# A change to a kernel

A Trainium2 kernel in raw Bass. Each change is traced through the code before it is run; then its result is given, and at the end why.

## The kernel

This version passes the check below. Parts that the changes do not touch are left out, as marked.

~~~python
from contextlib import ExitStack
import concourse.bass as bass
from concourse import mybir
F32 = mybir.dt.float32
BF16 = mybir.dt.bfloat16
F32R = mybir.dt.float32r
ALU = mybir.AluOpType
ACT = mybir.ActivationFunctionType
AX = mybir.AxisListType
P = 128
D = 256
FT = D // P
H = 16
HD = D // H
SLOT = 32
HG = H // 4
LN_EPS = 1e-5
RMS_EPS = 1.1920929e-07
NEG = -1e30
CYCLES = 3
LN_EXP_SET = 6
Q, K, V, R = range(4)
def build(nc, a, out):
    B, _, KT, NP = a["x"].shape
# ... lines 25 to 30 stand in the diff
    G1, G2 = a["gc_w1"].shape[1], a["gc_w2"].shape[1]
    N2 = 2 * T
    h1_dram = nc.dram_tensor("h1_scratch", (B, T, D), F32, kind="Internal").ap()
    ctx = ExitStack()
    with ctx:
        def sb(name, shape, dt=F32):
            return ctx.enter_context(nc.sbuf_tensor(name, shape, dt))
        def sem(name):
            return ctx.enter_context(nc.semaphore(name))
        ps = ctx.enter_context(nc.psum_tensor("ps", [P, 8, 512], F32))
        w_tok = sb("w_tok", [P, KT, D])
# ... lines 42 to 52 stand in the diff
        wuqT = sb("wuqT", [DL, HD])
        wdkv = sb("wdkv", [P, 2, HD])
        wukvT = sb("wukvT", [P, 2, 2 * HD])
        wqr = sb("wqr", [NR, HD])
        wkr = sb("wkr", [NR, HD])
        woT = sb("woT", [HD, HD])
        a_v = sb("a_v", [HD, HD])
        small = sb("small", [HD, 4, HD])
# ... lines 61 to 81 left out
        xb = sb("xb", [P, 2, KT, T])
# ... lines 83 to 86 left out
        ve = sb("ve", [P, 2, 1])
        rstd = sb("rstd", [P, 2, 1])
        hn = sb("hn", [P, 2, D])
        hnT = sb("hnT", [P, FT, T])
        qkv = sb("qkv", [P, 2, 2, 4, H, SLOT])
        sq = sb("sq", [P, 2, 2, H, HD])
# ... lines 93 to 105 stand in the diff
        hl = sb("hl", [P, 2, 2, 2, D])
        hk = sb("hk", [P, 2, 2, 2, D])
        st2 = sb("st2", [P, 2, 4, 6])
        mv2 = sb("mv2", [P, 2, 4, 2])
        ve2 = sb("ve2", [P, 2, 4])
        rstd2 = sb("rstd2", [P, 2, 4])
        hn2 = sb("hn2", [P, 2, 4, D])
        X = sb("X", [P, 2, FT, N2])
# ... lines 114 to 117 left out
        alpha = sb("alpha", [P, 2, 2])
        a1 = sb("a1", [P, 2, F1 // P, N2])
        a2 = sb("a2", [F2, 2, N2])
        a3 = sb("a3", [F3, 2, N2])
        th = sb("th", [P, 2, N2])
        cs = sb("cs", [P, 2, N2])
# ... lines 124 to 130 stand in the diff
        s_cp = sem("pool_constants")
        s_cv = sem("dve_constants")
        s_pw = sem("weight_products_ready")
        s_pwc = sem("weight_products_copied")
        x_loaded = [sem("x_loaded0"), sem("x_loaded1")]
        h1_stored = [sem("h1_stored0"), sem("h1_stored1")]
        tok_done = sem("tok_done")
        h_ready = sem("h_ready")
# ... lines 139 to 144 left out
        hnT_ready = sem("hnT_ready")
        qkv_done = sem("qkv_done")
        qkv_ready = sem("qkv_ready")
        sq_ready = sem("sq_ready")
        ss_ready = sem("ss_ready")
        ls_ready = sem("log_ready")
# ... lines 151 to 156 stand in the diff
        kT_ready = sem("kT_ready")
# ... lines 158 to 164 stand in the diff
        pv_done = sem("pv_done")
        ctx0_ready = sem("ctx0_ready")
        ctx1_ready = sem("ctx1_ready")
        ctx_transposed = sem("ctx_transposed")
        rden_done = sem("rden_done")
        att_ready = sem("att_ready")
# ... lines 171 to 181 left out
        cs_ready, u_ready = two("cs_ready"), two("u_ready")
        u1_ready, xd_ready, xp_ready = two("u1_ready"), two("x_dve"), two("x_pool")
        y_done, y_ready = two("y_transposed"), two("y_ready")
        block = ctx.enter_context(nc.Block())
        small_w = [
            (w_tok[:], a["w_tok"]),
# ... lines 188 to 193 stand in the diff
            (cn_w2[:], a["cn_w2"].rearrange("(t p) m -> p t m", p=P)),
            (cn_w3[:], a["cn_w3"]), (cn_w4[:], a["cn_w4"]),
            (cn_b1[:], a["cn_b1"]),
            (cn_b2[:], a["cn_b2"].rearrange("(p o) -> p o", o=1)),
            (cn_b3[:], a["cn_b3"].rearrange("(p o) -> p o", o=1)),
            (cn_b4[:, 0:1], a["cn_b4"].partition_broadcast(P)),
            (gc_w1[:], a["gc_w1"].rearrange("(t p) m -> p t m", p=P)),
            (gc_w2[:], a["gc_w2"]), (gc_w3[:], a["gc_w3"]),
            (gc_b1[:], a["gc_b1"].rearrange("(p o) -> p o", o=1)),
            (gc_b2[:], a["gc_b2"].rearrange("(p o) -> p o", o=1)),
# ... lines 204 to 212 stand in the diff
            with eng.Fori(0, B // 2 - 1) as i:
                step(i * 2 + 2, 0, True, True)
                step(i * 2 + 3, 1, True, True)
            step(B, 0, False, True)
        def later(m, n):
            return not isinstance(m, int) or m >= n
        @block.sync
# ... lines 220 to 228 stand in the diff
                sp.dma_start(xb[:, par, :, 1:T], a["x"][m]).then_inc(x_loaded[par], 16)
            def store_h1(m, par):
                sp.wait_ge(h1_ready, m * 2 + 1)
                sp.dma_start(h1_dram[m, 0:P, :], h1[:, par, 0, :]).then_inc(h1_stored[par], 16)
                sp.wait_ge(h1_ready, m * 2 + 2)
# ... lines 234 to 239 stand in the diff
            with sp.Fori(0, B // 2 - 1) as i:
                for par in range(2):
                    sp.wait_ge(tok_done, i * 4 + 2 * par + 2)
                    load_x(i * 2 + 2 + par, par)
                    store_h1(i * 2 + par, par)
            store_h1(B - 2, 0)
            store_h1(B - 1, 1)
            for par in range(2):
                sp.wait_ge(h1_stored[par], 16 * B)
            def load2(dst, i, c, s):
                for t in range(2):
                    src = h1_dram[:, t * P:t * P + TS[t], :].rearrange("(g n) p d -> g p n d", n=2)
                    sp.dma_start(dst[0:TS[t], c, t, :, :], src[i * 2 + c]).then_inc(s[c], 16)
# ... lines 253 to 255 left out
            def store_out(i, c):
                for t in range(2):
                    sp.wait_ge(y_ready[c], i * 2 + t + 1)
                    dst = out[:, t * P:t * P + TS[t], :].rearrange("(g n) p d -> g p n d", n=2)
                    sp.dma_start(dst[i * 2 + c], hk[0:TS[t], c, t, :, :]).then_inc(out_stored[c], 16)
            if B > 4:
                with sp.Fori(0, B // 4 - 1) as i:
                    for c in range(2):
                        sp.wait_ge(hn2_ready[c], i * 4 + 4)
                        load2(hl, i + 1, c, hl_loaded)
                    for c in range(2):
                        store_out(i, c)
                        sp.wait_ge(out_stored[c], i * 32 + 32)
# ... lines 269 to 271 left out
            for c in range(2):
                sp.wait_ge(out_stored[c], 32 * (B // 4))
        @block.gpsimd
        def _(pool):
            g = nc.gpsimd
            g.memset(ident[:], 0.0).then_inc(s_cp, 1)
            g.memset(mask0[:], 0.0).then_inc(s_cp, 1)
            g.memset(mask1[:], 0.0).then_inc(s_cp, 1)
            g.memset(sign[:], 1.0).then_inc(s_cp, 1)
            g.memset(power[:], -0.5).then_inc(s_cp, 1)
            g.memset(rms_eps[:], RMS_EPS).then_inc(s_cp, 1)
            pool.wait_ge(s_cp, 6)
            g.affine_select(out=ident[:], in_=ident[:], compare_op=ALU.not_equal, fill=1.0, base=0,
                            pattern=[[-1, P]], channel_multiplier=1).then_inc(s_cp, 1)
# ... lines 286 to 292 stand in the diff
                pool.wait_ge(semaphore, value).then_inc(pool_waits, 1)
            def norm(m, t):
                M = TS[t]
                n = m * 2 + t + 1
                wait(mv_ready, n)
                g.tensor_scalar(ve[:M, t, :], mv[:M, t, 1:2], LN_EPS, None, ALU.add).then_inc(ve_done, 1)
                pool.wait_ge(ve_done, n)
                g.tensor_tensor(rstd[:M, t, :], ve[:M, t, :], power[:M, 0:1], ALU.pow).then_inc(rstd_done, 1)
            def k_sum(m, par, t):
                M = TS[t]
                n = m * 2 + t + 1
                pool.wait_ge(qk_normed, n)
                k = qkv[:M, par, t, K, :, 0:HD]
                wk = wk_row[:M, :].rearrange("p (o d) -> p o d", o=1).to_broadcast([M, H, HD])
# ... lines 307 to 312 stand in the diff
                g.affine_select(out=v, in_=v, compare_op=ALU.is_ge, fill=0.0, base=0,
                                pattern=[[0, HG], [1, P]], channel_multiplier=-1).then_inc(m_done, 1)
                wait(e_done, m * 12 + 3 * i + 3)
                v = p1[:T1, i, :, :]
                g.affine_select(out=v, in_=v, compare_op=ALU.is_ge, fill=0.0, base=0,
                                pattern=[[0, HG], [1, T1]], channel_multiplier=-1).then_inc(m_done, 1)
            def residual(m, par):
                for t in range(2):
                    M = TS[t]
                    pool.wait_ge(att_ready, m * 2 + t + 1)
                    if later(m, 2):
                        pool.wait_ge(h1_stored[par], m * 16 - 16 * par)
                    g.tensor_tensor(h1[:M, par, t, :], h[:M, par, t, :], att[:M, t, :], ALU.add)\
                     .then_inc(h1_ready, 1)
            def step(n, par, new, old):
                if new:
                    norm(n, 0)
                    norm(n, 1)
                if old:
                    select(n - 1, 0)
                    select(n - 1, 1)
                if new:
                    k_sum(n, par, 0)
                if old:
# ... lines 337 to 345 stand in the diff
                for t in range(2):
                    M = TS[t]
                    wait(mv2_ready[c], i * 4 + 2 * t + 2)
                    g.tensor_scalar(ve2[:M, c, 2 * t:2 * t + 2], mv2[:M, c, 2 * t:2 * t + 2, 1], LN_EPS, None,
                                    ALU.add).then_inc(ve2_done[c], 1)
                    pool.wait_ge(ve2_done[c], i * 2 + t + 1)
# ... lines 352 to 354 left out
                    for n in range(2):
                        k = 2 * t + n
                        g.tensor_scalar(hn2[:M, c, k, :], hl[:M, c, t, n, :], mv2[:M, c, k, 0:1],
                                        rstd2[:M, c, k:k + 1], ALU.subtract, ALU.mult)\
                         .then_inc(hn2_ready[c], 1)
            def update_x1(i, c, cyc):
# ... lines 361 to 364 left out
                g.tensor_tensor(X[:, c, 1, :], X[:, c, 1, :], u1[:, c, :], ALU.subtract)\
# ... lines 366 to 375 left out
        def _(act):
            s = nc.scalar
            def copy(o, i_):
                return s.activation(o, i_, ACT.Copy)
            def exps(m, i):
# ... lines 381 to 390 stand in the diff
                a, b = t * P, t * P + TS[t]
                copy(hnT[:, :, a:b], ps[:, W[1 - t], 0:N2].rearrange("p (f n) -> p f n", f=FT)[:, :, a:b])\
                    .then_inc(hnT_ready, 1)
            def qkv_copy(m, par, t, f):
                M = TS[t]
                bank = ps[:M, WQ[t][f], :].rearrange("p (s h d) -> p s h d", s=4, d=HD)
                act.wait_ge(qkv_done, m * 4 + 2 * t + f + 1)
                s.activation(sq[:M, t, :, 8 * f:8 * f + 8, :], bank[:, Q:K + 1], ACT.Square).then_inc(sq_ready, 1)
                copy(qkv[:M, par, t, :, 8 * f:8 * f + 8, 0:HD], bank).then_inc(qkv_ready, 1)
            def rms(m, t):
                M = TS[t]
                n = m * 2 + t + 1
                act.wait_ge(ss_ready, n)
                s.activation(ls[:M, t, :], ss[:M, t, :], ACT.Ln, bias=rms_eps[:M, 0:1], scale=1.0 / HD)\
# ... lines 405 to 418 stand in the diff
                    .then_inc(ctx1_ready, 1)
            def step(n, par, new, old):
                if old:
                    qT_copy(n - 1)
                if new:
                    hnT_copy(n, 0)
                    qkv_copy(n, par, 0, 0)
                if old:
                    exps(n - 1, 0)
                if new:
                    qkv_copy(n, par, 0, 1)
                if old:
                    exps(n - 1, 1)
                if new:
                    rms(n, 0)
                    hnT_copy(n, 1)
                    qkv_copy(n, par, 1, 0)
                if old:
# ... lines 437 to 451 stand in the diff
                for f in range(FT):
                    act.wait_ge(x_done[c], i * 2 + f + 1)
                    copy(X[:, c, f, :], ps[:, 4 * c + f, 0:N2]).then_inc(x_ready[c], 1)
            def gnet(i, c):
                act.wait_ge(g_done[c], i * 3 + 1)
                s.activation(ga1[:, c, :], ps[:G1, 4 * c + 3, 0:2], ACT.Gelu, bias=gc_b1[:, 0:1],
                             scale=1.0 / T).then_inc(g_ready[c], 1)
# ... lines 459 to 462 left out
                s.activation(gth[:, c, :], ps[:, 4 * c + 3, 0:2], ACT.Tanh, bias=gc_b3[:, 1:2], scale=0.5)\
                 .then_inc(g_ready[c], 1)
            def layer(i, c, cyc, l):
                n = (i * CYCLES + cyc) * 5
                if l == 0:
                    for mt in range(2):
                        act.wait_ge(l_done[c], n + mt + 1)
                        s.activation(a1[:, c, mt, :], ps[:, 4 * c + mt, 0:N2], ACT.Gelu,
                                     bias=cn_b1[:, mt:mt + 1]).then_inc(l_ready[c], 1)
                elif l == 1:
                    act.wait_ge(l_done[c], n + 3)
                    s.activation(a2[:, c, :], ps[:, 4 * c + 2, 0:N2], ACT.Gelu, bias=cn_b2[:, 0:1])\
                     .then_inc(l_ready[c], 1)
                elif l == 2:
                    act.wait_ge(l_done[c], n + 4)
                    s.activation(a3[:, c, :], ps[:F3, 4 * c + 3, 0:N2], ACT.Gelu, bias=cn_b3[:, 0:1])\
                     .then_inc(l_ready[c], 1)
                else:
                    act.wait_ge(l_done[c], n + 5)
                    s.activation(th[:, c, :], ps[:, 4 * c + 2, 0:N2], ACT.Tanh, bias=cn_b4[:, 1:2], scale=0.5)\
# ... lines 483 to 488 left out
                for cyc in range(CYCLES):
                    for l in range(4):
                        for c in range(2):
                            layer(i, c, cyc, l)
        @block.vector
# ... lines 494 to 511 stand in the diff
            v.tensor_scalar(gc_b3[:, 1:2], gc_b3[:, 0:1], 0.5, None, ALU.mult)
            v.tensor_scalar(c_tf[:], sign[:], ar[:, 0:1], 0.3, ALU.mult, ALU.mult).then_inc(s_cv, 1)
            v.tensor_scalar(c_gf[:], sign[:], ar[:, 0:1], 0.7, ALU.mult, ALU.mult).then_inc(s_cv, 1)
            v.tensor_scalar(c_base[:], sign[:], 0.1, None, ALU.mult).then_inc(s_cv, 1)
            dve.wait_ge(s_pw, 4)
# ... lines 517 to 523 stand in the diff
                M = TS[t]
                dve.wait_ge(tok_done, m * 2 + t + 1)
                if later(m, 2):
                    dve.wait_ge(h1_ready, m * 2 + t - 3)
                v.tensor_tensor(h[:M, par, t, :], ps[:M, W[0], 0:D], tok_add[:M, t, :], ALU.add)\
                 .then_inc(h_ready, 1)
            def stats(m, par, t):
                M = TS[t]
                n = m * 2 + t + 1
                dve.wait_ge(h_ready, n)
                v.bn_stats(st[:M, t, :], h[:M, par, t, :]).then_inc(bn_done, 1)
                dve.wait_ge(bn_done, n).then_inc(dve_waits, 1)
                v.bn_aggr(mv[:M, t, :], st[:M, t, :]).then_inc(mv_ready, 1)
            def hn_apply(m, par, t):
                M = TS[t]
# ... lines 539 to 550 stand in the diff
                v.tensor_reduce(ss[:M, t, :], sq[:M, t].rearrange("p s h d -> p (s h) d"), AX.X, ALU.add)\
                 .then_inc(ss_ready, 1)
            def rms_mul(m, par, t):
                M = TS[t]
                dve.wait_ge(rs_ready, m * 2 + t + 1)
                qk = qkv[:M, par, t, Q:K + 1, :, 0:HD]
                r = rs[:M, t, :].rearrange("p (s h o) -> p s h o", s=2, o=1).to_broadcast([M, 2, H, HD])
                v.tensor_tensor(qk, qk, r, ALU.mult).then_inc(qk_normed, 1)
            def ctx0(m):
                dve.wait_ge(pv_done, m * 2 + 1)
# ... lines 561 to 571 stand in the diff
                    c = ps[:M, TT[t], :].rearrange("p (h d) -> p h d", d=SLOT)
                    dve.wait_ge(ctx_transposed, m * 2 + t + 1)
                    v.reciprocal(rden[:M, t, :], c[:, :, HD]).then_inc(rden_done, 1)
                    dve.wait_ge(rden_done, m * 2 + t + 1)
                    if later(m, 1):
                        dve.wait_ge(h1_ready, m * 2 + t - 1)
                    r = rden[:M, t, :].rearrange("p (h o) -> p h o", o=1).to_broadcast([M, H, HD])
                    v.tensor_tensor(att[:M, t, :].rearrange("p (h d) -> p h d", d=HD), c[:, :, 0:HD], r,
                                    ALU.mult).then_inc(att_ready, 1)
# ... lines 581 to 592 stand in the diff
                    embed(n, par, 0)
                    stats(n, par, 0)
                if old:
                    kT_copy(n - 1)
                if new:
                    hn_apply(n, par, 0)
                if old:
                    for i in range(3):
                        maxima(n - 1, i)
                if new:
                    embed(n, par, 1)
# ... lines 604 to 610 stand in the diff
                        rms_sum(n, t)
                        rms_mul(n, par, t)
                if old:
                    ctx0(n - 1)
                    attend(n - 1)
            images(dve, step)
            def stats2(i, c):
                for t in range(2):
                    M = TS[t]
# ... lines 620 to 625 left out
            def gsums(i, c):
                dve.wait_ge(x_ready[c], i * 2 + 2)
                v.tensor_reduce(gsum[:, c, :, :], X[:, c, :, :].rearrange("p f (n t) -> p (f n) t", t=T), AX.X,
                                ALU.add).then_inc(gsum_ready[c], 1)
            def alphas(i, c):
                dve.wait_ge(g_ready[c], i * 3 + 3)
                v.tensor_scalar(alpha[:, c, :], gth[:, c, :], c_gf[:, 0:1], c_base[:, 0:1], ALU.mult, ALU.add)\
                 .then_inc(alpha_ready[c], 1)
            def update(i, c, cyc):
# ... lines 635 to 637 left out
                v.tensor_scalar(cs[:, c, 0:T], th[:, c, 0:T], c_tf[:, 0:1], alpha[:, c, 0:1],
                                ALU.mult, ALU.add)
                v.tensor_scalar(cs[:, c, T:N2], th[:, c, T:N2], c_tf[:, 0:1], alpha[:, c, 1:2],
                                ALU.mult, ALU.add).then_inc(cs_ready[c], 1)
                dve.wait_ge(cs_ready[c], n)
                v.tensor_tensor(u0[:, c, :], X[:, c, 1, :], cs[:, c, :], ALU.mult).then_inc(u_ready[c], 1)
                v.tensor_tensor(u1[:, c, :], X[:, c, 0, :], cs[:, c, :], ALU.mult).then_inc(u1_ready[c], 1)
                dve.wait_ge(u_ready[c], n)
                dve.wait_ge(u1_ready[c], n)
                v.tensor_tensor(X[:, c, 0, :], X[:, c, 0, :], u0[:, c, :], ALU.add).then_inc(xd_ready[c], 1)
            def finish(i, c):
                dve.wait_ge(hk_loaded[c], i * 32 + 32)
                for t in range(2):
                    M = TS[t]
                    dve.wait_ge(y_done[c], i * 2 + t + 1)
                    y = hk[:M, c, t, :, :]
                    v.tensor_tensor(y, y, ps[:M, 4 * c + t, :].rearrange("p (n d) -> p n d", n=2), ALU.add)\
# ... lines 655 to 668 left out
        def _(pe):
            t_ = nc.tensor
            pe.wait_ge(s_w, N_W)
            t_.matmul(ps[:HD, 0, 0:HD], wdq[:], wuqT[:], start=True, stop=True).then_inc(s_pw, 1)
            for c in range(2):
                mm = t_.matmul(ps[:HD, 1, 0:HD], wdkv[:, c, :], wukvT[:, c, 0:HD], start=c == 0, stop=c == 1)
            mm.then_inc(s_pw, 1)
            for c in range(2):
                mm = t_.matmul(ps[:HD, 2, 0:HD], wukvT[:, c, HD:2 * HD], wdkv[:, c, :], start=c == 0, stop=c == 1)
            mm.then_inc(s_pw, 1)
# ... lines 679 to 689 stand in the diff
                    mm = t_.matmul(ps[:M, W[0], 0:D], xb[:, par, k, t * P:t * P + M], w_tok[:, k, :],
# ... lines 691 to 703 stand in the diff
                pe.wait_ge(hn_ready, m * 2 + t + 1)
                for f in range(FT):
                    mm = t_.transpose(ps[:, W[1 - t], f * T + t * P:f * T + t * P + M],
                                      hn[:M, t, f * P:f * P + P], ident[:M, :M])
                mm.then_inc(hnT_done, 1)
            def project(m, t, f):
# ... lines 710 to 732 stand in the diff
                    pe.wait_ge(m_done, m * 8 + 8)
                for j2 in range(2):
# ... lines 735 to 755 stand in the diff
                for j in range(4):
# ... lines 757 to 797 stand in the diff
                    pe.wait_ge(h_ready, n * 2 + 1)
                for i in range(4):
                    if old:
                        scores(o, i)
                    if new and i < 3:
                        tok(n, par, 1, range(i * KT // 3, (i + 1) * KT // 3))
                if new:
# ... lines 805 to 812 stand in the diff
                    pe.wait_ge(h_ready, n * 2 + 2)
# ... lines 814 to 820 stand in the diff
                if old:
                    scoresT(o, 1)
                if new:
                    pe.wait_ge(qkv_ready, n * 4 + 1)
                    hn_transpose(n, 1)
# ... lines 826 to 828 left out
                if old:
                    scoresT(o, 2)
                if new:
                    project(n, 1, 1)
                if old:
                    scoresT(o, 3)
                    if new:
                        pe.wait_ge(qkv_ready, n * 4 + 4)
                    pv(o, opar, 0)
                    pv(o, opar, 1)
# ... lines 839 to 843 left out
            def x_transpose(i, c):
                for f in range(FT):
                    for t in range(2):
                        M = TS[t]
                        if f == 0:
                            pe.wait_ge(hn2_ready[c], i * 4 + 2 * t + 2)
                        for n in range(2):
                            mm = t_.transpose(ps[:, 4 * c + f, n * T + t * P:n * T + t * P + M],
                                              hn2[:M, c, 2 * t + n, f * P:f * P + P], ident[:M, :M])
                    mm.then_inc(x_done[c], 1)
            def gnet(i, c):
                b = 4 * c + 3
                pe.wait_ge(gsum_ready[c], i + 1)
                for f in range(FT):
                    mm = t_.matmul(ps[:G1, b, 0:2], gc_w1[:, f, :], gsum[:, c, f, :], start=f == 0, stop=f == FT - 1)
                mm.then_inc(g_done[c], 1)
                pe.wait_ge(g_ready[c], i * 3 + 1)
                t_.matmul(ps[:G2, b, 0:2], gc_w2[:], ga1[:, c, :], start=True, stop=True).then_inc(g_done[c], 1)
                pe.wait_ge(g_ready[c], i * 3 + 2)
                t_.matmul(ps[:, b, 0:2], gc_w3r[:], ga2[:, c, :], start=True, stop=True).then_inc(g_done[c], 1)
            def layer(i, c, cyc, l):
                n = (i * CYCLES + cyc) * 5
                if l == 0:
                    for mt in range(2):
# ... lines 868 to 872 left out
                        for f in range(FT):
                            mm = t_.matmul(ps[:, 4 * c + mt, 0:N2], cn_w1[:, f, mt * P:mt * P + P], X[:, c, f, :],
                                           start=f == 0, stop=f == FT - 1)
                        mm.then_inc(l_done[c], 1)
                elif l == 1:
                    for f in range(2):
                        pe.wait_ge(l_ready[c], n + f + 1)
                        mm = t_.matmul(ps[:, 4 * c + 2, 0:N2], cn_w2[:, f, :], a1[:, c, f, :], start=f == 0, stop=f == 1)
                    mm.then_inc(l_done[c], 1)
                elif l == 2:
# ... lines 883 to 885 left out
                    t_.matmul(ps[:F3, 4 * c + 3, 0:N2], cn_w3[:], a2[:, c, :], start=True, stop=True)\
                      .then_inc(l_done[c], 1)
                else:
                    pe.wait_ge(l_ready[c], n + 4)
                    t_.matmul(ps[:, 4 * c + 2, 0:N2], cn_w4r[:], a3[:, c, :], start=True, stop=True)\
                      .then_inc(l_done[c], 1)
            def y_transpose(i, c):
                pe.wait_ge(xd_ready[c], i * CYCLES + CYCLES)
                pe.wait_ge(xp_ready[c], i * CYCLES + CYCLES)
                for t in range(2):
                    M = TS[t]
                    for n in range(2):
                        for f in range(FT):
                            mm = t_.transpose(ps[:M, 4 * c + t, n * D + f * P:n * D + f * P + P],
                                              X[:, c, f, n * T + t * P:n * T + t * P + M], ident[:, :])
                    mm.then_inc(y_done[c], 1)
# ... lines 902 to 919 left out
def kernel(**inputs):
# ... lines 921 to 927 left out
    S = 16
    gh, gw = Hh // S, Ww // S
    KT = C * S * S // P
    patches = x.reshape(B, C, gh, S, gw, S).transpose(0, 1, 3, 5, 2, 4).reshape(B, KT, P, gh * gw)
    w = lay("tok_W")
    arrays = {
        "x": patches.transpose(0, 2, 1, 3),
        "cls": np.asarray(inputs["cls_tok"]).reshape(1, D),
        "w_tok": w.T.reshape(KT, P, D).transpose(1, 0, 2),
# ... lines 937 to 941 left out
        "wq": lay("attn_q_norm_w"), "wk": lay("attn_k_norm_w"), "ar": lay("ffn_adaptive_range"),
# ... lines 943 to 958 left out
~~~

## The check

Each version is built for the chip and then run in the instruction-level simulator with its race detector on. The run must end, and the outputs must be finite and agree with the reference within bounds. A version can fail by a data race, a semaphore race, a deadlock, NaN or inf, wrong values, a read of memory that it has not written, or a refusal by the build. The simulator fills memory that was never written with NaN and refuses most reads of bytes that still belong to an earlier tile.

## Change 1, to the kernel above

~~~diff
--- before.py
+++ after.py
@@ -25,6 +25,8 @@
     T = NP + 1
     TS = [P, T - P]
     T1 = TS[1]
+    TE = T + T % 2
+    E1 = TE - P
     DL = a["wdq"].shape[0]
     NR = a["wqr"].shape[0]
     F1, F2, F3 = a["cn_w1"].shape[1], a["cn_w2"].shape[1], a["cn_w3"].shape[1]
@@ -42,11 +44,12 @@
         tok_add = sb("tok_add", [P, 2, D])
         w_qkv = sb("w_qkv", [P, 4, 8, HD])
         wk_row = sb("wk_row", [P, HD])
-        wq_col = sb("wq_col", [P, 1])
+        wq_row = sb("wq_row", [P, HD])
         ident = sb("ident", [P, P])
         ident_b = sb("ident_b", [P, P], BF16)
+        ident_r = sb("ident_r", [P, P], F32R)
         mask0 = sb("mask0", [P, 4, P], BF16)
-        mask1 = sb("mask1", [P, 2, T1 + 1], BF16)
+        mask1 = sb("mask1", [P, 2, E1], BF16)
         rms_eps = sb("rms_eps", [P, 1])
         power = sb("power", [P, 2 * H])
         wdq = sb("wdq", [DL, HD])
@@ -93,13 +96,14 @@
         ss = sb("ss", [P, 2, 2 * H])
         ls = sb("ls", [P, 2, 2 * H])
         rs = sb("rs", [P, 2, 2 * H])
-        qT = sb("qT", [P, HG, T])
-        kT = sb("kT", [P, HG, T])
-        qR = sb("qR", [P, HG, T + 1], F32R)
-        kR = sb("kR", [P, HG, T + 1], F32R)
-        mx = sb("mx", [P, 2, H, SLOT])
-        p0 = sb("p0", [P, 4, HG, T])
-        p1 = sb("p1", [P, 4, HG, T1])
+        q2 = sb("q2", [P, 2, H, 4, HD], F32R)
+        k2 = sb("k2", [P, 2, H, 4, HD], F32R)
+        qT = sb("qT", [P, H // 2, TE], F32R)
+        kT = sb("kT", [P, H // 2, TE], F32R)
+        mx = sb("mx", [P, 2, H])
+        mxT = sb("mxT", [H, TE], F32R)
+        p0 = sb("p0", [P, HG, 4, T])
+        p1 = sb("p1", [P, HG, 4, T1])
         ctxT = sb("ctxT", [P, HG, T])
         rden = sb("rden", [P, 2, H])
         att = sb("att", [P, 2, D])
@@ -124,7 +128,8 @@
         u0 = sb("u0", [P, 2, N2])
         u1 = sb("u1", [P, 2, N2])
         SA, SB, TT, TK, W = 0, (1, 2), (3, 4), 5, (6, 7)
-        KB = (TK, W[1])
+        QB = (TT[0], TT[1], TK, W[1])
+        KB = (SA, SB[0], SB[1], TT[0])
         WQ = ((W[0], W[1]), (W[1], W[0]))
         s_w = sem("weights_loaded")
         s_blk = sem("qkv_blocks_loaded")
@@ -151,6 +156,11 @@
         rs_ready = sem("rs_ready")
         qk_normed = sem("qk_normed")
         kw_done = sem("kw_done")
+        q_high = sem("q_high_parts")
+        k_high = sem("k_high_parts")
+        q2_ready = sem("q2_ready")
+        k2_ready = sem("k2_ready")
+        mxT_ready = sem("mxT_ready")
         k_ready = sem("k_ready")
         qk_transposed = sem("qk_transposed")
         qT_ready = sem("qT_ready")
@@ -158,7 +168,6 @@
         s_done = sem("scores_done")
         s_max = sem("scores_max")
         mx_transposed = sem("mx_transposed")
-        mx_added = sem("mx_added")
         t_done = sem("scoresT_done")
         e_done = sem("exp_done")
         m_done = sem("masked")
@@ -188,6 +197,7 @@
             (tok_add[:, 0, :], a["tok_b"].partition_broadcast(P)),
             (tok_add[:, 1, :], a["tok_b"].partition_broadcast(P)),
             (wk_row[:], a["wk"].partition_broadcast(P)),
+            (wq_row[:], a["wq"].partition_broadcast(P)),
             (wdq[:], a["wdq"]), (wuqT[:], a["wuqT"]), (wdkv[:], a["wdkv"]), (wukvT[:], a["wukvT"]),
             (wqr[:], a["wqr"]), (wkr[:], a["wkr"]), (woT[:], a["woT"]),
             (cn_w1[:], a["cn_w1"].rearrange("(t p) m -> p t m", p=P)),
@@ -204,9 +214,8 @@
             (gc_b3[:, 0:1], a["gc_b3"].partition_broadcast(P)),
             (ar[:], a["ar"].partition_broadcast(P)),
         ]
-        small_q = [(wq_col[SLOT * i:SLOT * i + HD, :], a["wq"].rearrange("(p o) -> p o", o=1))
-                   for i in range(4)]
-        N_W = 16 * (len(small_w) + len(small_q) + 1)
+        N_CV = 14
+        N_W = 16 * (len(small_w) + 1)
         def images(eng, step):
             step(0, 0, True, False)
             step(1, 1, True, True)
@@ -220,9 +229,6 @@
         def _(sp):
             for dst, src in small_w:
                 sp.dma_start(dst, src).then_inc(s_w, 16)
-            sp.wait_ge(s_cv, 2)
-            for dst, src in small_q:
-                sp.dma_start(dst, src).then_inc(s_w, 16)
             sp.wait_ge(s_w, N_W - 16)
             sp.dma_start(tok_add[0:1, 0, :], a["cls"]).then_inc(s_w, 16)
             def load_x(m, par):
@@ -234,6 +240,7 @@
                 sp.dma_start(h1_dram[m, P:T, :], h1[0:T1, par, 1, :]).then_inc(h1_stored[par], 16)
             load_x(0, 0)
             load_x(1, 1)
+            sp.wait_ge(s_cv, 1)
             sp.wait_ge(s_pwc, 5)
             for n in range(8):
                 sp.dma_start(w_qkv[HD * n:HD * n + HD, :, n, :], small[:, :, :]).then_inc(s_blk, 16)
@@ -286,7 +293,7 @@
             g.affine_select(out=mask0[:], in_=mask0[:], compare_op=ALU.is_ge, fill=NEG, base=0,
                             pattern=[[0, 4], [-1, P]], channel_multiplier=1).then_inc(s_cp, 1)
             g.affine_select(out=mask1[:], in_=mask1[:], compare_op=ALU.is_ge, fill=NEG, base=0,
-                            pattern=[[0, 2], [-1, T1 + 1]], channel_multiplier=1).then_inc(s_cp, 1)
+                            pattern=[[0, 2], [-1, E1]], channel_multiplier=1).then_inc(s_cp, 1)
             g.affine_select(out=sign[:], in_=sign[:], compare_op=ALU.is_ge, fill=-1.0, base=P // 2 - 1,
                             pattern=[[0, 1]], channel_multiplier=-1).then_inc(s_cp, 1)
             def wait(semaphore, value):
@@ -307,6 +314,15 @@
                 g.tensor_tensor(k, k, wk, ALU.mult).then_inc(kw_done, 1)
                 pool.wait_ge(kw_done, n)
                 g.tensor_tensor(k, k, qkv[:M, par, t, R, :, 0:HD], ALU.add).then_inc(k_ready, 1)
+            def low_parts(m, par, t):
+                M = TS[t]
+                n = m * 2 + t + 1
+                pool.wait_ge(q_high, n)
+                g.tensor_tensor(q2[:M, t, :, 1, :], qkv[:M, par, t, Q, :, 0:HD], q2[:M, t, :, 0, :].bitcast(F32),
+                                ALU.subtract).then_inc(q2_ready, 1)
+                pool.wait_ge(k_high, n)
+                g.tensor_tensor(k2[:M, t, :, 2, :], qkv[:M, par, t, K, :, 0:HD], k2[:M, t, :, 0, :].bitcast(F32),
+                                ALU.subtract).then_inc(k2_ready, 1)
             def select(m, i):
                 wait(e_done, m * 12 + 3 * i + 2)
                 v = p0[:, i, :, 0:P]
@@ -337,9 +353,12 @@
                     select(n - 1, 2)
                     select(n - 1, 3)
                 if new:
+                    low_parts(n, par, 0)
                     k_sum(n, par, 1)
                 if old:
                     residual(n - 1, 1 - par)
+                if new:
+                    low_parts(n, par, 1)
             pool.wait_ge(s_w, N_W)
             images(pool, step)
             def norm2(i, c):
@@ -381,10 +400,10 @@
                 for jj in range(2):
                     act.wait_ge(t_done, m * 12 + 3 * i + jj + 1)
                     s.activation(p0[:, i, 2 * jj:2 * jj + 2, :],
-                                 ps[:, TT[jj], 0:N2].rearrange("p (a b) -> p a b", b=T),
+                                 ps[:, TT[jj], 0:2 * TE].rearrange("p (a b) -> p a b", b=TE)[:, :, 0:T],
                                  ACT.Exp).then_inc(e_done, 1)
                 act.wait_ge(t_done, m * 12 + 3 * i + 3)
-                s.activation(p1[:T1, i, :, :], ps[:T1, TK, 0:4 * T1].rearrange("p (a b) -> p a b", b=T1),
+                s.activation(p1[:T1, i, :, :], ps[:T1, TK, 0:4 * E1].rearrange("p (a b) -> p a b", b=E1)[:, :, 0:T1],
                              ACT.Exp).then_inc(e_done, 1)
             def hnT_copy(m, t):
                 act.wait_ge(hnT_done, m * 2 + t + 1)
@@ -405,14 +424,19 @@
                  .then_inc(ls_ready, 1)
                 act.wait_ge(ls_ready, n)
                 s.activation(rs[:M, t, :], ls[:M, t, :], ACT.Exp, scale=-0.5).then_inc(rs_ready, 1)
+            def high_parts(m, par, t):
+                M = TS[t]
+                n = m * 2 + t + 1
+                for src, dst, normed, high in ((Q, q2[:M, t, :, 0:3:2, :], qk_normed, q_high),
+                                               (K, k2[:M, t, :, 0:2, :], k_ready, k_high)):
+                    act.wait_ge(normed, n)
+                    x_ = qkv[:M, par, t, src, :, 0:HD].rearrange("p h (o d) -> p h o d", o=1)
+                    copy(dst, x_.to_broadcast([M, H, 2, HD])).then_inc(high, 1)
             def qT_copy(m):
-                for jj in range(2):
-                    act.wait_ge(qk_transposed, m * 4 + jj + 1)
-                    v = ps[:, TT[jj], 0:N2].rearrange("p (a b) -> p a b", b=T)
-                    s.activation(qR[:, 2 * jj:2 * jj + 2, 0:T], v, ACT.Copy, scale=wq_col[:, 0:1])\
-                     .then_inc(qT_ready, 1)
-                    s.activation(qT[:, 2 * jj:2 * jj + 2, :], v, ACT.Copy, scale=wq_col[:, 0:1])\
-                     .then_inc(qT_ready, 1)
+                for b in range(4):
+                    act.wait_ge(qk_transposed, m * 8 + b + 1)
+                    copy(qT[:, 2 * b:2 * b + 2, :], ps[:, QB[b], 0:2 * TE].rearrange("p (a b) -> p a b", b=TE))\
+                        .then_inc(qT_ready, 1)
             def ctx1(m):
                 act.wait_ge(pv_done, m * 2 + 2)
                 copy(ctxT[:, 2:4, :], ps[:, W[0], 0:N2].rearrange("p (a b) -> p a b", b=T))\
@@ -437,15 +461,19 @@
                     exps(n - 1, 2)
                 if new:
                     qkv_copy(n, par, 1, 1)
+                if new:
+                    high_parts(n, par, 0)
                 if old:
                     exps(n - 1, 3)
                 if new:
                     rms(n, 1)
                 if old:
                     ctx1(n - 1)
+                if new:
+                    high_parts(n, par, 1)
             s.add_instruction(mybir.InstLoadActFuncSet(name=nc.get_next_instruction_name(), ins=[], outs=[],
                                                        engine=s.engine, act_func_set_id=LN_EXP_SET))
-            act.wait_ge(s_cv, 12)
+            act.wait_ge(s_cv, N_CV)
             act.wait_ge(s_cp, 10)
             images(act, step)
             def x_copy(i, c):
@@ -494,18 +522,20 @@
         def _(dve):
             v = nc.vector
             v.memset(w_qkv[:], 0.0).then_inc(s_cv, 1)
-            v.memset(wq_col[:], 0.0).then_inc(s_cv, 1)
-            v.memset(mx[:], 0.0).then_inc(s_cv, 1)
             v.memset(qkv[:], 0.0).then_inc(s_cv, 1)
             v.memset(xb[:, :, :, 0:1], 0.0).then_inc(s_cv, 1)
-            v.memset(kR[:, :, T:T + 1].bitcast(F32), 0.0).then_inc(s_cv, 1)
-            dve.wait_ge(s_cv, 4)
-            v.memset(qkv[:, :, :, K:V + 1, :, HD:HD + 1].rearrange("p a t s h o -> p (a t) (s h) o"), 1.0)\
-             .then_inc(s_cv, 1)
+            v.memset(mxT[:, T:TE].bitcast(F32), 0.0).then_inc(s_cv, 1)
+            v.memset(q2[:].bitcast(F32), 0.0).then_inc(s_cv, 1)
+            v.memset(k2[:].bitcast(F32), 0.0).then_inc(s_cv, 1)
+            dve.wait_ge(s_cv, 2)
+            v.memset(qkv[:, :, :, V, :, HD:HD + 1].rearrange("p a t h o -> p (a t) h o"), 1.0).then_inc(s_cv, 1)
             dve.wait_ge(s_w, N_W)
-            v.tensor_scalar(wq_col[:], wq_col[:], float(HD) ** -0.5, None, ALU.mult).then_inc(s_cv, 1)
+            v.tensor_scalar(wq_row[:], wq_row[:], float(HD) ** -0.5, None, ALU.mult).then_inc(s_cv, 1)
+            dve.wait_ge(s_cv, 8)
+            v.tensor_tensor(wk_row[:], wk_row[:], wq_row[:], ALU.mult).then_inc(s_cv, 1)
             dve.wait_ge(s_cp, 10)
             v.tensor_copy(ident_b[:], ident[:]).then_inc(s_cv, 1)
+            v.tensor_copy(ident_r[:], ident[:]).then_inc(s_cv, 1)
             v.tensor_copy(cn_w4r[:], cn_w4[:, 0:1].to_broadcast([F3, P]))
             v.tensor_copy(gc_w3r[:], gc_w3[:, 0:1].to_broadcast([G2, P]))
             v.tensor_scalar(cn_b4[:, 1:2], cn_b4[:, 0:1], 0.5, None, ALU.mult)
@@ -517,7 +547,7 @@
             v.tensor_copy(small[:, Q, :], ps[:HD, 0, 0:HD]).then_inc(s_pwc, 1)
             v.tensor_copy(small[:, K, :], ps[:HD, 1, 0:HD]).then_inc(s_pwc, 1)
             v.tensor_copy(a_v[:], ps[:HD, 2, 0:HD]).then_inc(s_pwc, 1)
-            v.tensor_copy(small[:, R, :], ps[:HD, 3, 0:HD]).then_inc(s_pwc, 1)
+            v.tensor_tensor(small[:, R, :], ps[:HD, 3, 0:HD], wq_row[:HD, :], ALU.mult).then_inc(s_pwc, 1)
             dve.wait_ge(s_pw, 5)
             v.tensor_copy(small[:, V, :], ps[:HD, 4, 0:HD]).then_inc(s_pwc, 1)
             def embed(m, par, t):
@@ -539,12 +569,9 @@
                 dve.wait_ge(rstd_done, m * 2 + t + 1)
                 v.tensor_scalar(hn[:M, t, :], h[:M, par, t, :], mv[:M, t, 0:1], rstd[:M, t, :],
                                 ALU.subtract, ALU.mult).then_inc(hn_ready, 1)
-            def add_max(m):
-                for jj in range(2):
-                    dve.wait_ge(mx_transposed, m * 2 + jj + 1)
-                    q = qT[:, 2 * jj:2 * jj + 2, :]
-                    v.tensor_tensor(q, q, ps[:, TT[jj], 0:N2].rearrange("p (a b) -> p a b", b=T), ALU.add)\
-                     .then_inc(mx_added, 1)
+            def mxT_copy(m):
+                dve.wait_ge(mx_transposed, m + 1)
+                v.tensor_copy(mxT[:, 0:T], ps[:H, TT[0], 0:T]).then_inc(mxT_ready, 1)
             def rms_sum(m, t):
                 M = TS[t]
                 dve.wait_ge(sq_ready, m * 4 + 2 * t + 2)
@@ -561,11 +588,10 @@
                 v.tensor_copy(ctxT[:, 0:2, :], ps[:, W[1], 0:N2].rearrange("p (a b) -> p a b", b=T))\
                  .then_inc(ctx0_ready, 1)
             def kT_copy(m):
-                for jj in range(2):
-                    dve.wait_ge(qk_transposed, m * 4 + 3 + jj)
-                    src = ps[:, KB[jj], 0:N2].rearrange("p (a b) -> p a b", b=T)
-                    v.tensor_copy(kR[:, 2 * jj:2 * jj + 2, 0:T], src).then_inc(kT_ready, 1)
-                    v.tensor_copy(kT[:, 2 * jj:2 * jj + 2, :], src).then_inc(kT_ready, 1)
+                for b in range(4):
+                    dve.wait_ge(qk_transposed, m * 8 + 5 + b)
+                    v.tensor_copy(kT[:, 2 * b:2 * b + 2, :], ps[:, KB[b], 0:2 * TE].rearrange("p (a b) -> p a b", b=TE))\
+                     .then_inc(kT_ready, 1)
             def attend(m):
                 for t in range(2):
                     M = TS[t]
@@ -581,12 +607,12 @@
             def maxima(m, i):
                 n = m * 12 + 3 * i
                 dve.wait_ge(s_done, n + 1)
-                v.tensor_reduce(mx[:, 0, i:H:4, HD], ps[:, SA, :].rearrange("p (a b) -> p a b", b=P),
+                v.tensor_reduce(mx[:, 0, 4 * i:4 * i + 4], ps[:, SA, :].rearrange("p (a b) -> p a b", b=P),
                                 AX.X, ALU.max, negate=True).then_inc(s_max, 1)
                 for jj in range(2):
                     dve.wait_ge(s_done, n + 2 + jj)
-                    v.tensor_reduce(mx[:T1, 1, i + 8 * jj:i + 8 * jj + 5:4, HD],
-                                    ps[:T1, SB[jj], 0:2 * (T + 1)].rearrange("p (a b) -> p a b", b=T + 1),
+                    v.tensor_reduce(mx[:T1, 1, 4 * i + 2 * jj:4 * i + 2 * jj + 2],
+                                    ps[:T1, SB[jj], 0:2 * TE].rearrange("p (a b) -> p a b", b=TE),
                                     AX.X, ALU.max, negate=True).then_inc(s_max, 1)
             def step(n, par, new, old):
                 if new:
@@ -604,7 +630,7 @@
                     stats(n, par, 1)
                 if old:
                     maxima(n - 1, 3)
-                    add_max(n - 1)
+                    mxT_copy(n - 1)
                 if new:
                     hn_apply(n, par, 1)
                     for t in range(2):
@@ -679,11 +705,9 @@
             t_.matmul(ps[:HD, 3, 0:HD], wkr[:], wqr[:], start=True, stop=True).then_inc(s_pw, 1)
             pe.wait_ge(s_pwc, 3)
             t_.matmul(ps[:HD, 4, 0:HD], a_v[:], woT[:], start=True, stop=True).then_inc(s_pw, 1)
-            pe.wait_ge(s_cv, 12)
+            pe.wait_ge(s_cv, N_CV)
             pe.wait_ge(s_pwc, 5)
             pe.wait_ge(s_cp, 10)
-            def bank(b, n, width):
-                return ps[:, b, 0:n * width].rearrange("p (a b) -> p a b", b=width)
             def tok(m, par, t, ks=None):
                 M = TS[t]
                 for k in range(KT) if ks is None else ks:
@@ -691,13 +715,10 @@
                                    start=k == 0, stop=k == KT - 1)
                 if ks is None or KT - 1 in ks:
                     mm.then_inc(tok_done, 1)
-            def mxT(m, jj):
-                for j2 in range(2):
-                    j = 2 * jj + j2
-                    for t in range(2):
-                        M = TS[t]
-                        mm = t_.transpose(ps[:, TT[jj], j2 * T + t * P:j2 * T + t * P + M],
-                                          mx[:M, t, 4 * j:4 * j + 4, :].rearrange("p h d -> p (h d)"), ident[:M, :M])
+            def mx_transpose(m):
+                for t in range(2):
+                    M = TS[t]
+                    mm = t_.transpose(ps[:H, TT[0], t * P:t * P + M], mx[:M, t, :], ident[:M, :M])
                 mm.then_inc(mx_transposed, 1)
             def hn_transpose(m, t):
                 M = TS[t]
@@ -710,23 +731,26 @@
                 M = TS[t]
                 t_.matmul(ps[:M, WQ[t][f], :], hnT[:, f, t * P:t * P + M],
                           w_qkv[:].rearrange("p s h d -> p (s h d)"), start=True, stop=True).then_inc(qkv_done, 1)
+            def heads(i):
+                for n in range(4):
+                    yield n, slice(P // 2 * (n % 2), P // 2 * (n % 2) + P // 2), 2 * i + n // 2, 4 * i + n
             def scoresT(m, i):
-                rows = slice(SLOT * i, SLOT * i + SLOT)
                 n = m * 12 + 3 * i
                 again = i > 0 or later(m, 1)
-                for jj in range(2):
-                    if again:
-                        pe.wait_ge(e_done, n - 2 + jj)
-                    for j2 in range(2):
-                        j = 2 * jj + j2
-                        mm = t_.matmul(ps[:, TT[jj], j2 * T:j2 * T + T], kT[rows, j, 0:P], qT[rows, j, :],
-                                       start=True, stop=True)
-                    mm.then_inc(t_done, 1)
+                def head(dst, rows, j, h, keys, queries):
+                    t_.matmul(dst, kT[rows, j, keys], qT[rows, j, queries], start=True, stop=False)
+                    return t_.matmul(dst, ident_r[0:H, h:h + 1].to_broadcast([H, keys.stop - keys.start]),
+                                     mxT[:, queries], start=False, stop=True)
+                for k, rows, j, h in heads(i):
+                    if again and k % 2 == 0:
+                        pe.wait_ge(e_done, n - 2 + k // 2)
+                    mm = head(ps[:, TT[k // 2], k % 2 * TE:k % 2 * TE + TE], rows, j, h, slice(0, P), slice(0, TE))
+                    if k % 2:
+                        mm.then_inc(t_done, 1)
                 if again:
                     pe.wait_ge(e_done, n)
-                for j in range(4):
-                    mm = t_.matmul(ps[:T1, TK, j * T1:j * T1 + T1], kT[rows, j, P:T], qT[rows, j, P:T],
-                                   start=True, stop=True)
+                for k, rows, j, h in heads(i):
+                    mm = head(ps[:T1, TK, k * E1:k * E1 + E1], rows, j, h, slice(P, T), slice(P, TE))
                 mm.then_inc(t_done, 1)
             def pv(m, par, jj):
                 if jj == 0:
@@ -735,21 +759,22 @@
                     j = 2 * jj + j2
                     for i in range(4):
                         t_.matmul(ps[SLOT * i:SLOT * i + SLOT, W[1 - jj], j2 * T:j2 * T + T],
-                                  qkv[:, par, 0, V, 4 * j + i, :], p0[:, i, j, :], start=True, stop=False,
+                                  qkv[:, par, 0, V, 4 * j + i, :], p0[:, j, i, :], start=True, stop=False,
                                   tile_position=(0, SLOT * i))
                     for i in range(4):
                         mm = t_.matmul(ps[SLOT * i:SLOT * i + SLOT, W[1 - jj], j2 * T + P:j2 * T + T],
-                                       qkv[:T1, par, 1, V, 4 * j + i, :], p1[:T1, i, j, :], start=False, stop=True,
+                                       qkv[:T1, par, 1, V, 4 * j + i, :], p1[:T1, j, i, :], start=False, stop=True,
                                        tile_position=(0, SLOT * i))
                 mm.then_inc(pv_done, 1)
-            def qk_transpose(m, par, slot, jj):
-                bank = TT[jj] if slot == Q else KB[jj]
+            def qk_transpose(x2, banks, b):
                 for j2 in range(2):
-                    j = 2 * jj + j2
+                    h = 2 * (2 * b + j2)
                     for t in range(2):
                         M = TS[t]
-                        mm = t_.transpose(ps[:, bank, j2 * T + t * P:j2 * T + t * P + M],
-                                          qkv[:M, par, t, slot, 4 * j:4 * j + 4, :], ident[:M, :M])
+                        ME = (P, E1)[t]
+                        mm = t_.matmul(ps[:, banks[b], j2 * TE + t * P:j2 * TE + t * P + ME],
+                                       x2[:M, t, h:h + 2, :, :].rearrange("p h s d -> p (h s d)"),
+                                       ident_r[:M, :ME], start=True, stop=True)
                 mm.then_inc(qk_transposed, 1)
             def ctx_transpose(m, t):
                 M = TS[t]
@@ -757,41 +782,45 @@
                     mm = t_.transpose(ps[:M, TT[t], j * P:j * P + P], ctxT[:, j, t * P:t * P + M], ident[:, :])
                 mm.then_inc(ctx_transposed, 1)
             def scores(m, i):
-                rows = slice(SLOT * i, SLOT * i + SLOT)
                 n = m * 12 + 3 * i
-                again = i > 0 or later(m, 1)
+                again = i > 0
                 if again:
                     pe.wait_ge(s_max, n - 2)
-                for j in range(4):
-                    t_.matmul(ps[:, SA, j * P:j * P + P], qR[rows, j, 0:P], kR[rows, j, 0:P],
-                              start=j == 0, stop=False)
+                for k, rows, j, h in heads(i):
+                    t_.matmul(ps[:, SA, k * P:k * P + P], qT[rows, j, 0:P], kT[rows, j, 0:P],
+                              start=k == 0, stop=False)
                 t_.matmul(ps[:, SA, :], ident_b[:], mask0[:].rearrange("p a b -> p (a b)"), start=False, stop=True)\
                   .then_inc(s_done, 1)
-                for jj in range(2):
-                    if again:
-                        pe.wait_ge(s_max, n - 1 + jj)
-                    bank = ps[:T1, SB[jj], 0:2 * (T + 1)].rearrange("p (a b) -> p a b", b=T + 1)
-                    for j2 in range(2):
-                        t_.matmul(bank[:, j2, :], qR[rows, 2 * jj + j2, P:T], kR[rows, 2 * jj + j2, :],
-                                  start=j2 == 0, stop=False)
-                    t_.matmul(bank[:, :, P:T + 1], ident_b[:T1, :T1], mask1[:T1], start=False, stop=True)\
-                      .then_inc(s_done, 1)
+                for k, rows, j, h in heads(i):
+                    if again and k % 2 == 0:
+                        pe.wait_ge(s_max, n - 1 + k // 2)
+                    bank = ps[:T1, SB[k // 2], 0:2 * TE].rearrange("p (a b) -> p a b", b=TE)
+                    t_.matmul(bank[:, k % 2, :], qT[rows, j, P:T], kT[rows, j, :], start=k % 2 == 0, stop=False)
+                    if k % 2:
+                        t_.matmul(bank[:, :, P:TE], ident_b[:T1, :T1], mask1[:T1], start=False, stop=True)\
+                          .then_inc(s_done, 1)
             def step(n, par, new, old):
                 o, opar = n - 1, 1 - par
                 if new:
                     pe.wait_ge(x_loaded[par], n * 8 + 16 - 8 * par)
                     if later(n, 1):
                         pe.wait_ge(qkv_ready, n * 4)
-                    tok(n, par, 0)
+                    tok(n, par, 0, range(0, KT // 2))
                 if old:
                     if later(o, 1):
                         pe.wait_ge(att_ready, o * 2)
-                    pe.wait_ge(qk_normed, o * 2 + 2)
-                    qk_transpose(o, opar, Q, 0)
-                    qk_transpose(o, opar, Q, 1)
-                    pe.wait_ge(k_ready, o * 2 + 2)
-                    qk_transpose(o, opar, K, 0)
-                    qk_transpose(o, opar, K, 1)
+                        pe.wait_ge(s_max, o * 12)
+                    pe.wait_ge(q2_ready, o * 2 + 2)
+                    for b in range(4):
+                        qk_transpose(q2, QB, b)
+                    pe.wait_ge(k2_ready, o * 2 + 2)
+                    for b in range(4):
+                        if KB[b] in QB:
+                            pe.wait_ge(qT_ready, o * 4 + QB.index(KB[b]) + 1)
+                        qk_transpose(k2, KB, b)
+                if new:
+                    tok(n, par, 0, range(KT // 2, KT))
+                if old:
                     pe.wait_ge(qT_ready, o * 4 + 4)
                     pe.wait_ge(kT_ready, o * 4 + 4)
                 if new:
@@ -805,8 +834,7 @@
                     hn_transpose(n, 0)
                 if old:
                     pe.wait_ge(s_max, o * 12 + 12)
-                    mxT(o, 0)
-                    mxT(o, 1)
+                    mx_transpose(o)
                 if new:
                     if not old:
                         pe.wait_ge(s_blk, 128)
@@ -814,7 +842,7 @@
                     pe.wait_ge(hnT_ready, n * 2 + 1)
                     project(n, 0, 0)
                 if old:
-                    pe.wait_ge(mx_added, o * 2 + 2)
+                    pe.wait_ge(mxT_ready, o + 1)
                     scoresT(o, 0)
                 if new:
                     project(n, 0, 1)
~~~

### Trace

1. Hunks in order.
- TE = T + T%2, E1 = TE - P; mask1's width becomes E1; wq_col becomes wq_row; ident_r in F32R.
- New F32R tiles q2, k2, qT, kT, mxT; qR and kR removed; mx shrinks; p0 and p1 indexed [group, head].
- Banks: QB = (3,4,5,7), KB = (0,1,2,3).
- New semaphores q_high, k_high, q2_ready, k2_ready, mxT_ready; mx_added removed.
- wq_row DMA joins small_w; small_q and its s_cv wait removed; N_CV = 14; N_W recounted; `sp.wait_ge(s_cv, 1)` added.
- Pool: low_parts. ACT: exps on a TE pitch, high_parts, four-bank qT_copy.
- DVE: new memsets, wq folded into wk_row and small[R], mxT_copy, four-bank kT_copy, maxima reindexed.
- PE: mx_transpose, heads(), two-matmul scoresT, pv index swap, qk_transpose as matmul, scores rewritten, tok split in halves, new waits.

2. s_cv count. Six memsets give 6, the V-column memset 7, wq_row scale 8, wk_row product 9, ident_b 10, ident_r 11, c_tf, c_gf, c_base 14. N_CV = 14 matches. `dve.wait_ge(s_cv, 2)` puts the qkv memset before the V column, and `dve.wait_ge(s_cv, 8)` puts the wq_row scale before both later DVE reads. N_W drops the four small_q DMAs together with their issue.

3. Who reads wk_row, and after what? DVE now rewrites it in place: `v.tensor_tensor(wk_row[:], wk_row[:], wq_row[:], ALU.mult)`. Pool's k_sum reads it with only `pool.wait_ge(s_w, N_W)` at start. In k_sum(0), `pool.wait_ge(qk_normed, n)` waits on DVE's rms_mul, which depends on PE work behind `pe.wait_ge(s_cv, N_CV)`. That chain orders the write.

4. q2 and k2 initial memsets. ACT waits `s_cv, N_CV` before high_parts. Pool's low_parts waits q_high, which follows. PE also waits N_CV. Slot 3 stays zero in both tiles, so the first reads find written bytes.

5. Reuse of q2 and k2, which have no par axis. In step n, PE reads image n-1 in qk_transpose while ACT later writes image n in high_parts(n, par, 0). ACT first runs qT_copy(n-1), waiting qk_transposed up to m*8+4, which covers the q2 reads. The k2 reads end at m*8+8. The k2 write waits `k_ready` n, descended from project(n,0,·), and ACT has waited t_done in exps(n-1,0). Those matmuls come later on PE, and the Trainium skill page "TensorE: Matmul & The Clock Gate" states that matmuls complete in program order. Both tiles are covered.

6. Arithmetic. q2 = [hi, lo, hi, 0], k2 = [hi, hi, lo, 0], so the contraction over 64 rows gives hi·hi + lo·hi + hi·lo. Pair index h = 2(2b+j2) lands in qT[:, 2b+j2]; heads(i) gives j = 2i + n//2, rows half n%2, head 4i+n. For i=3, n=3: j=7, rows 64:128, head 15. The key becomes kn·wk·wq·s + R·wq·s, with wq_row scaling the columns d of small[R]; this equals the old scaling of q along d. mx column 4i+k is head 4i+k, the ident_r column h selects mxT row h, and p0[:, j, i] is head 4j+i as in the V index. Consistent.

7. Padding. `ident_r[:M, :ME]` with M=T1, ME=E1 gives a zero extra column. mask1's extra column gets NEG because p - col < 0 for p < T1. mxT[:, T:TE] is memset. If T were even that slice would be empty; the old code used T+1 for the same purpose, and NP is not printed.

8. PSUM banks at the start of step n. QB writes 3, 4 after `att_ready, o*2`; bank 5 after exps(o-1,3), known through m_done waited in pv; bank 7 after `qkv_ready, n*4` and ctx0(o-1), which precedes attend on DVE. In the last step (new false) the printed `qkv_ready, n*4 + 4` of the prior step covers bank 7. KB banks 0, 1, 2 follow `s_max, o*12`; bank 3 follows `qT_ready, o*4 + 1`. The first scores write waits kT_ready o*4+4, which replaces the removed `later(m, 1)` wait. For o=0 banks 0 to 4 follow s_pwc 5. mx_transpose into bank 3 follows kT_ready; scoresT(o,0) follows mxT_ready. The split tok group stays alone in bank 6; tok for t=1 also uses bank 6 only.

9. Deadlock check. PE in step n waits q2_ready o*2+2, from Pool's last item of step o, needing q_high from ACT's end of step o, after ctx1(o-1), which needs pv of step o on PE, already issued. Pool's residual(n-1) needs att_ready, from ctx_transpose in step n, placed in lines left out. ACT high_parts(n,0) precedes exps(n-1,3) and needs qk_normed n*2+1: DVE rms_sum(n,0), rms_mul(n,0), which need mxT_copy before, and of which rms_mul(n,0) needs rms(n,0) already done. k_ready needs Pool k_sum(n,0), after select(n-1,0) and (n-1,1), whose exps are earlier on ACT. PE scoresT(o,3) waits e_done from exps(o,2), earlier too. low_parts(n,0) follows select(n-1,3), needing exps(n-1,3). k_sum(n,1) needs rms(n,1). No cycle appears.

10. Row tiles in scores. The old code used one `rows` slice per call, so all matmuls into a bank shared a row tile. Now `heads(i)` alternates rows 0:64 and 64:128. For i=0: k=0 writes ps[:, 0, 0:128] from partitions 0:64, and k=1 writes ps[:, 0, 128:256] from partitions 64:128, back to back, `start=k == 0`, with no wait. The Trainium skill page "PSUM — Partial Sum Buffer" states that different row tiles cannot access one bank at the same time, that software must synchronise them, and that two such writes of one tiling mode into one bank × quadrant raise the collision error. The row of the tile position follows the operands' start partition, so these are row tiles 0 and 64, both writing all four quadrants of bank SA. Does any line separate them? The only waits in scores are on s_max, taken `if again` before k=0 or for even k. Nothing stands between k=0 and k=1. The SB loop repeats it: k=0 and k=1 share SB[0]. This is an unordered bank conflict at scores(0,0), in step 1.

11. scoresT. head k=0 issues a row-0 matmul plus a 16-row ident_r matmul at row 0, then k=1 issues from rows 64:128 into the same TT bank, followed by a row-0 accumulate onto the same columns. The same conflict, met later.

12. Legality and space. F32R outputs come from ACT Copy and DVE copy, as qR and kR did; Pool's tensor_tensor writing F32R, and the step-0 broadcast stationary operand, are new, and the Trainium skill does not say whether the builder takes them. PSUM widths: 2·TE and 4·E1 fit 512 if T is near 197. SBUF grows by 16 KiB for q2, k2, about 6 KiB net for qT, kT, less 4 KiB of mx; the total cannot be formed because declarations are left out.

13. Weighing. Counts, values and cross-engine orders close. The printed lines show matmuls from two row tiles writing one bank with no wait between them, on every schedule, first in scores(0,0). A build refusal for space or operands is possible and would come earlier, but nothing printed establishes it. The forecast is a PSUM bank conflict reported as a data race.

Verdict before the run: it fails with a data race (chance of passing: 25 in 100).

### Result

The version failed with a data race.

~~~text
PsumBankConflict: PSUM bank conflict (core 0): PE WRITE(ps) and the earlier PE WRITE(ps) both use PSUM bank 0, partitions 0-31, and nothing orders them: the earlier instruction is PE instruction #66 and engine PE is only synchronized with PE instructions through #65. PSUM collision: two Tensor Engine matmuls from different row tiles (stationary operands at SBUF partitions 0 and 64, tiling mode 64x128) write the same PSUM bank quadrant (partitions 0-127 and 0-127) without ordering. The PE array runs different row tiles of one tiling mode concurrently; on trn2 this is NRT error 1004 (PSUM_COLLISION) at 4 or more fp32 columns per matmul and silently wrong sums at 1-2 columns.
Prior Instruction I-1837 :  PE Matmult wait:S[h_ready]>=3 out=[dt.float32@ps_set:[[4096, 128], [1, 128]]] in=[dt.float32r@kT_set:[[1584, 64], [1, 128]], dt.float32r@qT_set:[[1584, 64], [1, 128]]] start_tensor_calc=True stop_tensor_calc=False tile_size=(64, 128) tile_position=(0, 0) 
Current Instruction I-1838 :  PE Matmult out=[dt.float32@ps_set+128:[[4096, 128], [1, 128]]] in=[dt.float32r@kT_set+101376:[[1584, 64], [1, 128]], dt.float32r@qT_set+101376:[[1584, 64], [1, 128]]] start_tensor_calc=False stop_tensor_calc=False tile_size=(64, 128) tile_position=(64, 0) 
~~~

## Trying a fix

Step 10 found this fault. Instructions I-1837 and I-1838 are k=0 and k=1 of scores(0, 0): row tiles 0 and 64, mode 64x128, bank 0, column offsets 0 and 128. Giving all four heads of a call one row half also covers SB and the same-mode pairs of step 11.

~~~diff
--- before.py
+++ after.py
@@ -734,5 +734,5 @@
             def heads(i):
                 for n in range(4):
-                    yield n, slice(P // 2 * (n % 2), P // 2 * (n % 2) + P // 2), 2 * i + n // 2, 4 * i + n
+                    yield n, slice(P // 2 * (i % 2), P // 2 * (i % 2) + P // 2), 4 * (i // 2) + n, 4 * i + n
             def scoresT(m, i):
                 n = m * 12 + 3 * i
@@ -760,9 +760,11 @@
                     for i in range(4):
                         t_.matmul(ps[SLOT * i:SLOT * i + SLOT, W[1 - jj], j2 * T:j2 * T + T],
-                                  qkv[:, par, 0, V, 4 * j + i, :], p0[:, j, i, :], start=True, stop=False,
+                                  qkv[:, par, 0, V, 4 * j + i, :],
+                                  p0[:, 2 * jj + i % 2, 2 * j2 + i // 2, :], start=True, stop=False,
                                   tile_position=(0, SLOT * i))
                     for i in range(4):
                         mm = t_.matmul(ps[SLOT * i:SLOT * i + SLOT, W[1 - jj], j2 * T + P:j2 * T + T],
-                                       qkv[:T1, par, 1, V, 4 * j + i, :], p1[:T1, j, i, :], start=False, stop=True,
+                                       qkv[:T1, par, 1, V, 4 * j + i, :],
+                                       p1[:T1, 2 * jj + i % 2, 2 * j2 + i // 2, :], start=False, stop=True,
                                        tile_position=(0, SLOT * i))
                 mm.then_inc(pv_done, 1)
~~~

Calls now alternate row halves, and s_max or e_done waits separate them. Head 8*(i//2)+2*n+i%2 sits in score slot 4*i+n; mx and ident_r keep that slot, and pv reads the matching p0 and p1. No count or space changes. In odd scoresT calls a row-64 matmul still precedes the 16-row mxT matmul at row 0. Their tiling modes should differ, but the check may want an order there; that is the main risk. Chance of passing: 64 in 100.

The patched version passed the check.

The passing run confirms the new row grouping and the matching `p0` and `p1` indices on the inputs checked, and the different-mode pair that the forecast feared raised no error. It is not a run on a chip. The patch cures the fault with no added wait; it gives up only neighbouring row halves within a call. Waits between the row tiles in `scores` and `scoresT` would be another place to mend. The three edits were tested together only.

## Why change 1 failed

The rule comes from the Trainium skill page "PSUM — Partial Sum Buffer": different row tiles of one tiling mode must not write one bank × quadrant at once, and software has to order them, disjoint columns or not. Before the change, one `rows = slice(SLOT * i, SLOT * i + SLOT)` per call kept the head matmuls of a bank in one row tile. For a chip that page gives an error at four or more fp32 columns per matmul, so the fault is not only the simulator's.

The trace in hindsight. Step 10 decided it and named the exact pair. Its remark that all matmuls into a bank formerly shared a row tile overlooks the mask matmul, whose `ident_b` operand is not limited to `rows`. Step 5 is true for the high_parts(n, par, 0) that it names; for t=1 the wait on `m * 2 + t + 1` comes from project(n, 1, ·), and the closure holds there too. Step 11's second conflict in `scoresT` was not reached, so no run shows whether its original order is a fault: a 16-row matmul stands between the two 64-row ones. The patched version gives both 64-row matmuls one row tile, but in odd calls keeps the 16-row matmul at row 0 beside them, and the check accepted that. Step 9 rested on left-out lines for ctx_transpose, step 7 left the parity of T open, and step 12 guessed T near 197; the stride 1584 = 8 × 198 gives TE = 198. Step 12 is false in "about 6 KiB net for qT, kT": qR and kR are removed, so at T = 197 the four old tiles' 12,640 bytes per partition become 12,672, a net of 32 bytes. Step 12's doubts about the builder are settled: it accepted the space, Pool's F32R output and the broadcast stationary operand.

To carry over. When a change repacks heads so that a matmul's operands start at different partitions within one loop, list the start partition and the PSUM bank of each consecutive matmul. Matmuls from two row tiles of one tiling mode that write one bank quadrant need a wait or an explicit drain between them or separate banks, even at disjoint columns; or the heads can be regrouped, as in the patch, so that such neighbours share one row tile.
